# A change to a kernel

A Trainium2 kernel in raw Bass. Each change is traced through the code before it is run; then its result is given, and at the end why.

## The inputs

From the reference program:

~~~python
kernel_name = 'mk_prb_d2_jaxref_r8_669eb8'
~~~

The reference program's inputs, by name, type and shape:

~~~text
L0_attn_x: float32 [8, 256, 256]
L0_attn_Wqkv_w: float32 [288, 256]
L0_attn_Wqkv_b: float32 [288]
L0_attn_out_w: float32 [256, 256]
L0_attn_out_b: float32 [256]
L0_ffn_wq_gate: int32 [704, 256]
L0_ffn_s_gate: float32 [704]
L0_ffn_wq_up: int32 [704, 256]
L0_ffn_s_up: float32 [704]
L0_ffn_wq_down: int32 [256, 704]
L0_ffn_s_down: float32 [256]
L1_attn_wq_codes: float32 [256, 2048]
L1_attn_wq_scales: float32 [8, 2048]
L1_attn_bq: float32 [2048]
L1_attn_wk_codes: float32 [256, 2048]
L1_attn_wk_scales: float32 [8, 2048]
L1_attn_bk: float32 [2048]
L1_attn_wv_codes: float32 [256, 2048]
L1_attn_wv_scales: float32 [8, 2048]
L1_attn_bv: float32 [2048]
L1_attn_wo_codes: float32 [2048, 256]
L1_attn_wo_scales: float32 [64, 256]
L1_attn_bo: float32 [256]
L1_ffn_gate_w: float32 [16, 256]
L1_ffn_w1: float32 [16, 176, 256]
L1_ffn_w2: float32 [16, 256, 176]
L1_ffn_w3: float32 [16, 176, 256]
L1_ffn_sw1: float32 [352, 256]
L1_ffn_sw2: float32 [256, 352]
L1_ffn_sw3: float32 [352, 256]
~~~

## The kernel

This version passes the check below. Parts that the changes do not touch are left out, as marked.

~~~python
from contextlib import ExitStack
import numpy as np
import concourse.bass as bass
from concourse import mybir
F32 = mybir.dt.float32
R32 = mybir.dt.float32r
I32 = mybir.dt.int32
U32 = mybir.dt.uint32
ALU = mybir.AluOpType
ACT = mybir.ActivationFunctionType
AX = mybir.AxisListType
ds = bass.ds
P = 128
SEQS, SEQ, D = 8, 256, 256
TOKENS = SEQS * SEQ
DC = D // P
PAIR = 2 * SEQ
TURNS = TOKENS // PAIR
TP = PAIR // P
EPS = 1e-5
HEADS0, HD0 = 16, 16
QKV0 = D + 2 * HD0
HID = 704
ZERO_POINT = 128.0
HT = [min(m, HID - P) for m in range(0, HID, P)]
HEADS1, HD1 = 16, 128
FEAT = HEADS1 * HD1
BLOCK = 32
EXPERTS, INTER, SHARED = 16, 176, 352
ST = [min(m, SHARED - P) for m in range(0, SHARED, P)]
REP = P // HD0
SMALL = DC + 1 + 2 * len(HT) + 2 * HD0
TILES = TOKENS // P
MASKED = -1.0e30
class Signal:
    def __init__(self, sem, per_turn=0, head=0):
        self.sem, self.per_turn, self.head = sem, per_turn, head
    def at(self, turn, n):
        return turn * self.per_turn + (self.head + n)
def stage_layer0(nc, ctx, dram):
    QW = D + P + HD0
    V_AT = P - HD0
    def sb(name, shape, dt=F32):
        return nc.alloc_sbuf_tensor(name, shape, dt)
    def psum(name):
        return ctx.enter_context(nc.psum_tensor(name, [P, 512], F32))
    def sem(name):
        return ctx.enter_context(nc.semaphore(name))
    PC = 256
    CHUNKS = DC * FEAT // PC
    AHEAD = 4
# ... lines 52 to 60 left out
    q_both = s_both[:, :, 0:DC, :]
# ... lines 62 to 83 left out
    q3 = sb("q3", [P, 2, HEADS0 // DC, SEQ], R32)
# ... lines 85 to 103 left out
    s_gate, s_up = (small[:, DC + 1 + i * len(HT):DC + 1 + (i + 1) * len(HT)] for i in range(2))
    bv = small[:, SMALL - 2 * HD0:].rearrange("p (i d) -> p i d", i=2)
    half_gate = sb("half_gate", [P, len(HT)])
    scale_h = sb("scale_h", [P, len(HT)])
# ... lines 108 to 113 left out
    minus_half = sb("minus_half", [P, 2 * TP])
    vf = sb("vf", [P, 2, 2, HD0])
    neg_max = sb("neg_max", [P, 2, 4])
    sums = sb("sums", [P, TP, HEADS0])
# ... lines 118 to 143 left out
    DC_HEADS = HEADS0 // DC
    def heads_of(j, nj):
        return [c * DC_HEADS + j + a for a in range(nj) for c in range(DC)]
# ... lines 147 to 150 left out
    NU = len(turn_units)
    units = [(p, *u) for p in range(TURNS) for u in turn_units]
    ALL = len(units)
    group_end = [max(n for n, u in enumerate(turn_units) if u[:2] == (s, t)) for s in range(2) for t in range(2)]
    EARLY = 10
    NF = 2 * len(HT)
    front = [("xT", 0, 0), ("xT", 0, 1), ("q", 0, 0), ("q", 0, 1), ("kv", 0, 0), ("kv", 0, 1)] + [("ffn", 0, i) for i in range(EARLY)]
    SHARED_ITEMS = [("ffs", n) for n in range(2 * len(ST))] + [("close", 2 * len(ST))]
    PAIRS = [("sum", i) for i in range(TP // 2)]
    BACK = [SHARED_ITEMS + PAIRS + [("logit", 0)] for p in range(TURNS - 1)]
    BACK.append([("logit", 0)] + SHARED_ITEMS + PAIRS)
    BANKED = len(BACK[0]) - 1
    END = (TURNS - 1) * NU + 32 + len(BACK[-1])
    FFN_AT = [(3, 5, 7)] + [(1, 2, 5, 6, 7, 8, 10, 11, 12, 13, 14, 15, 16)] * (TURNS - 1)
    OUT_AT = [(14, 18, 24, 28)] + [(20, 22, 24, 28)] * (TURNS - 2) + [(17, 19, 21, 28)]
    XN1_AT = [(16, 20, 26, 30)] + [(22, 24, 26, 30)] * (TURNS - 2) + [(19, 21, 23, 30)]
    NORM_AT = [tuple(n + 1 for n in at) for at in XN1_AT]
    BACK_AT = [(32, 33, 34, 35, 36, 37, 38, 39, 40, 47)] * (TURNS - 2) + [(32, 33, 34, 35, 36, 37, 38, 39, 40, 41)] + [tuple(32 + n for n in range(len(BACK[-1])))]
    early, late = [[] for _ in range(END)], [[] for _ in range(END)]
    back_at, sums_at, ctx_at, ctx_high_at, xn1_at, ln_stats_at, ln_at = {}, {}, {}, {}, {}, {}, {}
    for p in range(TURNS):
        b = p * NU
        for n, i in zip(FFN_AT[p], range(EARLY if p == 0 else 0, NF + 1)):
            early[b + n].append(("ffn", p, i))
        if p:
            early[b + 3].append(("kv", p, 1))
        if p + 1 < TURNS:
            for half in range(2):
                ln_stats_at[b + 11 + half] = ln_at[b + 14 + half] = (p + 1, half)
            for n, item in zip((16, 16, 17, 18, 21), (("xT", p + 1, 0), ("xT", p + 1, 1), ("q", p + 1, 0), ("q", p + 1, 1), ("kv", p + 1, 0))):
                early[b + n].append(item)
        for i, (n, out, xn1_done, normed) in enumerate(zip(group_end, OUT_AT[p], XN1_AT[p], NORM_AT[p])):
# ... lines 183 to 188 left out
        for n, at in enumerate(BACK_AT[p]):
            back_at.setdefault(b + at, []).append((p, n))
    for g, item in ctx_at.items():
        early[g].append(item)
    for g in range(END):
        late[g].sort(key=lambda item: item[0] == "out")
    order = front + [i for a, b in zip(early, late) for i in a + b if i[0] != "ffn" or i[2] < NF]
    NI = len(order)
    number = {item: n for n, item in enumerate(order)}
    acted = [i for i in order if i[0] in ("xT", "q", "kv", "ctx", "norm") or (i[0] == "ffn" and i[2] % 2 == 0)]
    act_number = {item: n for n, item in enumerate(acted)}
    LAST = NI - 3
    def chunk_of(p, n):
        if p == TURNS - 1:
            return None if n in LAST_FREE or n >= CHUNKS + len(LAST_FREE) else n - sum(m < n for m in LAST_FREE)
        return None if n % 3 == 2 else n // 3 * 2 + n % 3
    LAST_FREE = (3, 9, 14, 15, 16)
    BIAS_AT = (0, 5, 5, 3)
    def ctx_before(p, i):
        return ("ctx", p, i - 1) if i else ("ctx", p - 1, TP - 1)
    def bank(item):
        return ps_m[-1 if number[item] >= LAST else number[item] % len(ps_m)]
    def back_count(p, n):
        return BANKED * p + sum(kind != "close" for kind, _ in BACK[p][:n])
    def back_bank(p, n):
        return ps_m[-1] if p == TURNS - 1 and back_count(p, n) % 2 != back_count(p, 0) % 2 else ps_b
    def stats_of(i):
        return TP + i
    qkv_parts = [(raw_qkv[:, :, 0:D], [w[:, :, 0:D] for w in w_qkv], HD0 ** -0.5),
                 (raw_qkv[:, :, D:D + P], [w[:, :, D:D + P] for w in w_qkv], 1.0),
                 (raw_qkv[:, :, D + P:], [w_v[:, :, i, :] for i in range(2)], 1.0)]
# ... lines 220 to 222 left out
    OUT_WEIGHTS, LATE_AT, LATE_LOADS = 1, 1, 6
    own = sem("dve_own")
    x_half, x_got = sem("x_half"), sem("x_got")
# ... lines 226 to 233 left out
    rstd_ok = sem("rstd_ok")
    ln_done = sem("ln_done")
    item_full = Signal(sem("item_full"))
    item_act = Signal(sem("item_act"))
    item_done = Signal(sem("item_done"), head=len(ps_m))
    q_out = [sem(f"q_out{s}") for s in range(2)]
    q3_got = [sem(f"q3_got{s}") for s in range(2)]
    s_full = Signal(sem("s_full"))
    max_ok = Signal(sem("max_ok"))
    p_ok = Signal(sem("p_ok"), head=2)
# ... lines 244 to 268 left out
    def sync(sp):
        def load_chunk(n):
            m, half, at = n // CHUNKS, n % CHUNKS // (CHUNKS // 2), n % (CHUNKS // 2) * PC
            sp.dma_start(codes[:, n % AHEAD, :], dram["w_codes"][m, half, :, at:at + PC]).then_inc(w_in[n % AHEAD].sem, 16)
            sp.dma_start(scales[:, n % AHEAD, :], dram["w_scales"][m, half, :, at:at + PC].unsqueeze(1).to_broadcast([P // BLOCK, BLOCK, PC]))\
                .then_inc(w_in[n % AHEAD].sem, 16)
        def chunk(n):
            m, half, h = n // CHUNKS, n % CHUNKS // (CHUNKS // 2), n % (CHUNKS // 2) * (PC // HD1)
            if n % 4 == 0:
                sp.dma_start(dram["xs"].rearrange("(u t p) n -> u p t n", u=4 * TURNS, p=P)[n // 4],
                             zeros[:].unsqueeze(1).to_broadcast([P, CLEARED, D])).then_inc(cleared, 16)
            sp.wait_ge(w_done, n + 1)
            for i in range(2):
                sp.dma_start(dram["w_head"][m, h:h + PC // HD1, :, i * D + half * HD1:i * D + (half + 1) * HD1].rearrange("h p n -> p h n"),
                             parts[i][:, n % 2, :].bitcast(F32).rearrange("p (h n) -> p h n", n=HD1)).then_inc(w_out[n % 2].sem, 16)
            if n + AHEAD < TURNS * CHUNKS:
                load_chunk(n + AHEAD)
        def load_x(p):
            sp.dma_start(x_in[:, p % 2, :, :], dram["x"].rearrange("(u t p) n -> u p t n", t=TP, p=P)[p]).then_inc(x_got, 16)
        def store_q(p, c):
            sp.wait_ge(item_done.sem, item_done.at(0, number["q", p, c] + 1))
            if p:
                sp.wait_ge(q3_got[1], 64 * p)
            for s in range(2):
                sp.dma_start(dram["q_scr"][s, c].rearrange("i p t -> p i t"),
                             q_both[:, :, c, s * SEQ:(s + 1) * SEQ].bitcast(F32)).then_inc(q_out[s], 16)
        def load_q(p, s):
            sp.wait_ge(q_out[s], 16 * DC * (p + 1))
            if p:
                sp.wait_ge(s_full.sem, s_full.at(0, (p - 1) * NU + (s + 1) * NU // 2))
            for c in range(DC):
                for a in range(2):
                    at = (2 * c + a) * 2 * HD0
                    sp.dma_start(q3[at:at + 2 * HD0, s].bitcast(F32).rearrange("p j t -> p (j t)"),
                                 dram["q_scr"][s, c].rearrange("i (d j) t -> (i d) (j t)", d=HD0)).then_inc(q3_got[s], 16)
        def store_normed(p):
            sp.wait_ge(item_done.sem, item_done.at(0, number["norm", p, TP - 1] + 1))
            sp.dma_start(dram["xn1"][p], xn1[:].rearrange("p t n -> p (t n)")).then_inc(xn1_out.sem, 16)
            for i in range(2):
                sp.dma_start(dram["xn1T"][2 * p + i], xn1T[i][:].bitcast(F32).rearrange("p c n -> p (c n)")).then_inc(xT_out.sem, 16)
        def store_sum(p):
            sp.wait_ge(b_done.sem, b_done.at(0, back_count(p, BACK[p].index(PAIRS[-1]) + 1)))
            sp.dma_start(dram["x1"][p], x1[p % 2][:].rearrange("p t n -> p (t n)")).then_inc(x1_out.sem, 16)
        def store_logits(p):
            sp.wait_ge(b_done.sem, b_done.at(0, back_count(p, BACK[p].index(("logit", 0)) + 1)))
            sp.dma_start(dram["logits"][p], lgT[:]).then_inc(lg_out.sem, 16)
        for half, landed in enumerate((x_half, x_got)):
            a = half * TP // 2
            sp.dma_start(x_in[:, 0, a:a + TP // 2, :], dram["x"][a * P:(a + TP // 2) * P, :].rearrange("(t p) n -> p t n", p=P))\
                .then_inc(landed, 16)
        for dst, name, landed in ((raw_qkv, "w_qkv", qkv_in), (small, "small", qkv_in), (raw_gate, "w_gate", gate_up_in),
                                  (raw_up, "w_up", gate_up_in)):
            sp.dma_start(dst[:], dram[name]).then_inc(landed, 16)
        sp.dma_start(ob[:], dram["out_b"].partition_broadcast(P)).then_inc(ob_in, 16)
        for n in range(AHEAD):
            load_chunk(n)
        late_loads = [(raw_down, "w_down"), (raw_o, "w_o"), (raw_s2, "w_s2"), (raw_gw, "w_gw"), (raw_s13, "w_s13")]
        for dst, name in late_loads:
            sp.dma_start(dst[:], dram[name]).then_inc(late_in, 16)
        sp.dma_start(s_down[:], dram["s_down"].rearrange("(a n) -> a n", a=1).partition_broadcast(P)).then_inc(late_in, 16)
        for i in range(2):
            sp.sem_inc(w_out[i].sem, 32)
        for c in range(DC):
            store_q(0, c)
        load_q(0, 0)
        load_q(0, 1)
        load_x(1)
        sp.wait_ge(zero_ok, 1)
        for g in range(ALL):
            p, n = divmod(g, NU)
            if n == 0 and p:
                load_q(p, 1)
            if n in (17, 18) and p + 1 < TURNS:
                store_q(p + 1, n - 17)
            if n == 18 and p + 1 < TURNS:
                load_q(p + 1, 0)
            if chunk_of(p, n) is not None:
                chunk(p * CHUNKS + chunk_of(p, n))
            if n == 5 and 0 < p < TURNS - 1:
                sp.wait_ge(x1_ok.sem, x1_ok.at(0, TP * p))
                load_x(p + 1)
            if n == 8 and p:
                store_normed(p - 1)
            if n == 17 and p:
                store_sum(p - 1)
            if n == 23 and p:
                store_logits(p - 1)
        sp.wait_ge(item_done.sem, item_done.at(0, number["ffn", TURNS - 1, NF - 1] + 1))
        sp.wait_ge(h_low.sem, h_low.at(0, len(HT) * TURNS))
        sp.wait_ge(cleared, 64 * TURNS)
        sp.wait_ge(x1_out.sem, x1_out.at(TURNS - 1, 0))
        for i in range(2):
            sp.wait_ge(w_out[i].sem, w_out[i].at(TURNS * CHUNKS // 2, 0))
        return store_normed, store_logits, store_sum
    def gpsimd(pool):
# ... lines 364 to 376 left out
        def inverse_root(at, k):
            roots[0] += 1
            pool.wait_ge(var_ok, roots[0])
            pool.tensor_tensor(rstd[:, at:at + k], var_eps[:, at:at + k], minus_half[:, at:at + k], ALU.pow).then_inc(rstd_ok, 1)
        def split(n):
            b, a = n % 2, n % AHEAD
            pool.wait_ge(w_in[a].sem, w_in[a].at(n // AHEAD + 1, 0))
            pool.wait_ge(w_out[b].sem, w_out[b].at(n // 2, 0))
            if n < CHUNKS:
                pool.tensor_scalar(scales[:, a, :], scales[:, a, :], HD1 ** -0.5, None, ALU.mult).then_inc(scaled, 1)
                pool.wait_ge(scaled, n + 1)
            pool.tensor_tensor(parts[0][:, b, :], codes[:, a, :], scales[:, a, :], ALU.mult).then_inc(w_own, 1)
            pool.wait_ge(w_own, 2 * n + 1)
            pool.tensor_tensor(codes[:, a, :], codes[:, a, :], scales[:, a, :], ALU.mult).then_inc(w_own, 1)
            pool.wait_ge(w_own, 2 * n + 2)
            pool.tensor_tensor(parts[1][:, b, :], codes[:, a, :], parts[0][:, b, :].bitcast(F32), ALU.subtract).then_inc(w_done, 1)
        def hidden_low(p, m):
            pool.wait_ge(h_high.sem, h_high.at(0, len(HT) * p + m + 1))
            pool.tensor_tensor(hT[1][:, m, :], gated[:, m % 2, :], hT[0][:, m, :].bitcast(F32), ALU.subtract).then_inc(h_low.sem, 1)
        def lows(items):
            for kind, p, i in items:
                if kind == "ffn" and i % 2 == 0 and i:
                    hidden_low(p, i // 2 - 1)
        def output_bias(p):
            pool.wait_ge(ln_done, TP * (p + 1))
            pool.tensor_tensor(x_in[:, p % 2], x_in[:, p % 2], ob[:].unsqueeze(1).to_broadcast([P, TP, D]), ALU.add).then_inc(biased, 1)
        def context_low(p, i):
            pool.wait_ge(ctx_high.sem, ctx_high.at(0, TP * p + i + 1))
            pool.tensor_tensor(cT[1][:, i, :, :].rearrange("p c n -> p (c n)"), ctx_f[:],
                               cT[0][:, i, :, :].rearrange("p c n -> p (c n)").bitcast(F32), ALU.subtract).then_inc(ctx_low.sem, 1)
# ... lines 407 to 413 left out
        for g in range(END):
            p, n = divmod(g, NU)
            if 0 < p < TURNS and n == BIAS_AT[p]:
                output_bias(p)
# ... lines 418 to 420 left out
                if kind == "out":
                    inverse_root(stats_of(i), 1)
            if g in ctx_high_at:
                context_low(*ctx_high_at[g])
            lows(early[g])
            if p < TURNS and chunk_of(p, n) is not None and p * CHUNKS + chunk_of(p, n) >= 2:
                split(p * CHUNKS + chunk_of(p, n))
    def scalar(act):
        act.sem_inc(p_ok.sem, 2)
        def exps(g):
            p, s, t, j, nj = units[g]
            w = (t + 1) * P
            act.wait_ge(max_ok.sem, max_ok.at(0, g + 1))
            for a, h in enumerate(heads_of(j, nj)):
                last = act.activation(probs[:, g % 3, a * w:(a + 1) * w], ps_s[g % 2][:, a * w:(a + 1) * w], ACT.Exp,
                                      bias=neg_max[:, g % 2, a:a + 1], scale=1.0,
                                      accum_out=sums[:, 2 * s + t, h:h + 1])
            last.then_inc(p_ok.sem, 1)
        def high_probs(g):
            act.wait_ge(t_full.sem, t_full.at(0, g + 1))
            if g == 0:
                act.wait_ge(down_ready, 1)
            act.wait_ge(pv_ok.sem, pv_ok.at(0, g - 1))
            act.activation(pT[0][:, g % 2, :], ps_t[:], ACT.Copy).then_inc(t_high.sem, 1)
        def high_of(item, dst, src, bias=None):
            act.wait_ge(item_full.sem, item_full.at(0, number[item] + 1))
            if bias is None:
                act.activation(dst, src, ACT.Copy).then_inc(item_act.sem, 1)
            else:
                act.activation(dst, src, ACT.Identity, bias=bias).then_inc(item_act.sem, 1)
        def shared(p, n):
            kind, i = BACK[p][n]
            at = back_count(p, n)
            if (kind == "ffs" and i % 2 == 0 and i) or kind == "close":
                m = i // 2 - 1
                act.wait_ge(b_done.sem, b_done.at(0, at))
                if m == 0:
                    for s in range(2):
                        act.wait_ge(q_out[s], min(p + 1, TURNS) * 16 * DC)
                act.activation(sT[0][:, m, :], gated_s[:, m % 2, :], ACT.Copy).then_inc(hs_high.sem, 1)
            if kind == "ffs" and i % 2 == 0:
# ... lines 462 to 465 left out
        def ffn_parts(item):
            _, p, i = item
            m = i // 2
            if i % 2 == 0 and m:
                act.wait_ge(item_done.sem, item_done.at(0, number["ffn", p, i - 1] + 1))
                if m == 1 and p:
                    act.wait_ge(item_full.sem, item_full.at(0, number["out", p - 1, TP - 1] + 1))
                act.activation(hT[0][:, m - 1, :], gated[:, (m - 1) % 2, :], ACT.Copy).then_inc(h_high.sem, 1)
            if i % 2 == 0 and i < NF:
                act.wait_ge(item_full.sem, item_full.at(0, number[item] + 1))
                act.wait_ge(h_low.sem, h_low.at(0, len(HT) * p + m - 1))
                act.activation(gated[:, m % 2, :], bank(item)[:], ACT.Tanh, scale=half_gate[:, m:m + 1]).then_inc(item_act.sem, 1)
        def early_item(item):
            kind, p, i = item
            if kind == "xT":
                high_of(item, xnT[0][:, i, :], bank(item)[:])
            if kind == "q":
                high_of(item, qT[0][:, i, :], bank(item)[:], bq[:, i:i + 1])
            if kind == "kv":
                act.wait_ge(item_full.sem, item_full.at(0, number[item] + 1))
                act.activation(k3[0:P // DC, i, 0, :], bank(item)[0:P // DC, 0:SEQ], ACT.Identity, bias=bk[0:P // DC])
                act.activation(k3[P // DC:P, i, 1, :], bank(item)[P // DC:P, 0:SEQ], ACT.Identity, bias=bk[P // DC:P])\
                    .then_inc(item_act.sem, 1)
            if kind == "ffn":
                ffn_parts(item)
        act.wait_ge(qkv_in, 32)
        for raw, (high, _), scale in qkv_parts:
            act.activation(high, raw, ACT.Copy, scale=scale).then_inc(qkv_high, 1)
        for item in front:
            if item[0] == "q" and item[2] == 0:
                act.wait_ge(const_ok, 2)
                act.activation(ident_r[:], ident[:], ACT.Copy).then_inc(consts_r, 1)
                act.activation(mask_r[:], mask_f[:], ACT.Copy).then_inc(consts_r, 1)
                act.wait_ge(small_ok, 3)
                act.wait_ge(pads_zero, 2)
            early_item(item)
        def step(g):
            if 2 <= g < ALL + 2:
                high_probs(g - 2)
            if g < ALL:
                exps(g)
            if g in ctx_high_at:
                p, i = ctx_high_at[g]
                act.wait_ge(item_done.sem, item_done.at(0, number["ctx", p, i] + 1))
                act.activation(cT[0][:, i, :, :].rearrange("p c n -> p (c n)"), ctx_f[:], ACT.Copy).then_inc(ctx_high.sem, 1)
            for item in early[g]:
                early_item(item)
            for at in back_at.get(g, ()):
                shared(*at)
            if g in sums_at:
                p, i = sums_at[g]
                act.wait_ge(rinv_ok.sem, rinv_ok.at(0, TP * p + i + 1))
                act.activation(rinv_wide[:].rearrange("p (h d) -> p h d", h=HEADS0),
                               rinv[:].unsqueeze(2).to_broadcast([P, HEADS0, HD0]), ACT.Copy).then_inc(wide_ok.sem, 1)
            if g in ctx_at:
                _, p, i = ctx_at[g]
                act.wait_ge(pv_ok.sem, pv_ok.at(0, p * NU + group_end[i] + 1))
                if p or i:
                    act.wait_ge(item_done.sem, item_done.at(0, number[ctx_before(p, i)] + 1))
                act.activation(ctx_raw[:], ps_c[:, 0:D], ACT.Copy).then_inc(item_act.sem, 1)
            for item in late[g]:
                kind, p, i = item
                if kind == "norm":
                    if i == 0:
                        act.wait_ge(xT_out.sem, xT_out.at(p, 0))
                        act.wait_ge(late_ready, len(late_parts))
                    high_of(item, xn1T[0][:, :, i * P:(i + 1) * P], bank(item)[:, 0:D].rearrange("p (c n) -> p c n", c=DC))
            if LATE_AT <= g < LATE_AT + len(late_parts):
                raw, (high, _) = late_parts[g - LATE_AT]
                if g == LATE_AT:
                    act.wait_ge(late_in, 16 * LATE_LOADS)
                    act.wait_ge(pads_zero, 3)
                act.activation(high, raw, ACT.Copy).then_inc(late_high, 1)
        for g in range(ALL):
            step(g)
        return step
    def vector(dve):
        dve.sem_inc(item_done.sem, len(ps_m))
        dve.sem_inc(t_low.sem, 1)
        dve.sem_inc(b_done.sem, 1)
        dve.sem_inc(hs_low.sem, 2)
        linked = [0]
        def count(ins):
            linked[0] += 1
            ins.then_inc(own, 1)
        def settle():
            dve.wait_ge(own, linked[0])
        def link(ins):
            count(ins)
            settle()
        def statistics(at, xs):
            for t, x in enumerate(xs):
                count(dve.bn_stats(stats[:, at + t, :], x))
            settle()
            for t in range(len(xs)):
                count(dve.bn_aggr(mv[:, at + t, :], stats[:, at + t, :]))
            settle()
            dve.tensor_scalar(var_eps[:, at:at + len(xs)], mv[:, at:at + len(xs), 1], EPS, None, ALU.add).then_inc(var_ok, 1)
        roots = [0]
        def normalise(at, xs, outs, done):
            roots[0] += 1
            dve.wait_ge(rstd_ok, roots[0])
            for t, (x, out) in enumerate(zip(xs, outs)):
                dve.tensor_scalar(out, x, mv[:, at + t, 0:1], rstd[:, at + t:at + t + 1], ALU.subtract, ALU.mult).then_inc(done, 1)
        def tiles_of(t):
            return [t[:, i, :] for i in range(TP)]
        def low_of(item, dst, src, high, bias=None):
            dve.wait_ge(item_act.sem, item_act.at(0, act_number[item] + 1))
            if bias is None:
                dve.tensor_tensor(dst, src, high.bitcast(F32), ALU.subtract).then_inc(item_done.sem, 1)
            else:
                dve.scalar_tensor_tensor(out=dst, in0=src, scalar=bias, in1=high.bitcast(F32), op0=ALU.add,
                                         op1=ALU.subtract).then_inc(item_done.sem, 1)
        def ffn_tile(item):
            _, p, i = item
# ... lines 581 to 583 left out
            if i % 2 == 0:
                dve.wait_ge(item_act.sem, item_act.at(0, act_number[item] + 1))
                dve.scalar_tensor_tensor(out=gated[:, m % 2, :], in0=gated[:, m % 2, :], scalar=1.0, in1=bank(item)[:],
                                         op0=ALU.add, op1=ALU.mult).then_inc(item_done.sem, 1)
            else:
                dve.wait_ge(item_full.sem, item_full.at(0, number[item] + 1))
                dve.wait_ge(item_done.sem, item_done.at(0, number[item]))
                dve.scalar_tensor_tensor(out=gated[:, m % 2, :], in0=bank(item)[:], scalar=scale_h[:, m:m + 1], in1=gated[:, m % 2, :],
                                         op0=ALU.mult, op1=ALU.mult).then_inc(item_done.sem, 1)
        def shared(p, n):
            kind, i = BACK[p][n]
# ... lines 595 to 619 left out
        def keys_values(item):
            s, out = item[2], bank(item)
            dve.wait_ge(item_act.sem, item_act.at(0, act_number[item] + 1))
            for c in range(DC):
                low_rows = slice(c * P // DC + 2 * HD0, (c + 1) * P // DC)
                dve.scalar_tensor_tensor(out=k3[low_rows, s, c, :], in0=out[low_rows, 0:SEQ], scalar=bk[low_rows],
                                         in1=k3[low_rows, s, c, :].bitcast(F32), op0=ALU.add, op1=ALU.subtract)
            by_part = out[:, SEQ:SEQ + 4 * HD0].rearrange("p (t i d) -> p i t d", t=2, i=2)
            link(dve.tensor_tensor(vf[:, s], by_part[:, 0], bv, ALU.add))
            link(dve.tensor_tensor(vf[:, s], vf[:, s], by_part[:, 1], ALU.add))
            v_high, v_low = (v_wide[:, i * TP * P:(i + 1) * TP * P].rearrange("p (t n) -> p t n", n=P)[:, 2 * s:2 * s + 2, V_AT:]
                             for i in range(2))
            link(dve.tensor_copy(v_high, vf[:, s]))
            dve.tensor_tensor(v_low, vf[:, s], v_high.bitcast(F32), ALU.subtract).then_inc(item_done.sem, 1)
        def early_item(item):
            kind, p, i = item
            if kind == "xT":
                low_of(item, xnT[1][:, i, :], bank(item)[:], xnT[0][:, i, :])
            if kind == "q":
                low_of(item, qT[1][:, i, :], bank(item)[:], qT[0][:, i, :], bq[:, i:i + 1])
            if kind == "kv":
                keys_values(item)
            if kind == "ffn":
                ffn_tile(item)
        def context(item):
            _, p, i = item
            dve.wait_ge(item_full.sem, item_full.at(0, number[item] + 1))
            dve.wait_ge(item_act.sem, item_act.at(0, act_number[item] + 1))
            if p or i:
                dve.wait_ge(ctx_low.sem, ctx_low.at(0, TP * p + i))
            dve.tensor_tensor(ctx_f[:], bank(item)[:, 0:D], ctx_raw[:], ALU.mult).then_inc(item_done.sem, 1)
        def residual(item):
            _, p, i = item
            dve.wait_ge(item_full.sem, item_full.at(0, number[item] + 1))
            link(dve.tensor_tensor(both_f[:], bank(item)[:, D:2 * D], s_down[:], ALU.mult))
            dve.tensor_tensor(both_f[:], bank(item)[:, 0:D], both_f[:], ALU.add).then_inc(item_done.sem, 1)
        def residual_sum(item):
            _, p, i = item
            dve.wait_ge(item_done.sem, item_done.at(0, number[item] + 1))
            if i == 0:
                dve.wait_ge(biased, p + 1)
                if p >= 2:
                    dve.wait_ge(x1_out.sem, x1_out.at(p - 1, 0))
            dve.tensor_tensor(x1[p % 2][:, i, :], x_in[:, p % 2, i, :], both_f[:], ALU.add).then_inc(x1_ok.sem, 1)
            dve.wait_ge(x1_ok.sem, x1_ok.at(0, TP * p + i + 1))
            statistics(stats_of(i), [x1[p % 2][:, i, :]])
# ... lines 666 to 673 left out
        dve.tensor_scalar(var_eps[:, 0:TP], mv[:, 0:TP, 1], EPS, None, ALU.add).then_inc(var_ok, 1)
        normalise(0, tiles_of(x_in[:, 0]), tiles_of(xn), ln_done)
        for n, (raw, (high, low), scale) in enumerate(qkv_parts):
            dve.wait_ge(qkv_high, n + 1)
            dve.scalar_tensor_tensor(out=low, in0=raw, scalar=scale, in1=high.bitcast(F32), op0=ALU.mult, op1=ALU.subtract)\
                .then_inc(qkv_ready, 1)
        dve.wait_ge(qkv_in, 32)
        dve.tensor_scalar(bq, bq, HD0 ** -0.5, None, ALU.mult).then_inc(small_ok, 1)
        dve.tensor_scalar(half_gate[:], s_gate, 0.5, None, ALU.mult).then_inc(small_ok, 1)
        dve.wait_ge(small_ok, 2)
        dve.tensor_tensor(scale_h[:], half_gate[:], s_up, ALU.mult).then_inc(small_ok, 1)
        dve.wait_ge(small_ok, 3)
        for item in front:
# ... lines 687 to 691 left out
        def step(g):
            if g < ALL:
                nh = DC * units[g][4]
                dve.wait_ge(s_full.sem, s_full.at(0, g + 1))
                dve.tensor_reduce(neg_max[:, g % 2, 0:nh], ps_s[g % 2][:].rearrange("p (h k) -> p h k", h=nh), AX.X,
                                  ALU.max, negate=True).then_inc(max_ok.sem, 1)
            if 2 <= g < ALL + 2:
                dve.wait_ge(t_high.sem, t_high.at(0, g - 1))
                dve.tensor_tensor(pT[1][:, g % 2, :], ps_t[:], pT[0][:, g % 2, :].bitcast(F32), ALU.subtract)\
                    .then_inc(t_low.sem, 1)
            for item in late[g - 1] if g else ():
                if item[0] == "out":
                    residual_sum(item)
            if g in sums_at:
                p, i = sums_at[g]
                dve.wait_ge(p_ok.sem, p_ok.at(0, p * NU + group_end[i] + 1))
                dve.reciprocal(rinv[:], sums[:, i, :]).then_inc(rinv_ok.sem, 1)
            if g in xn1_at:
                p, i = xn1_at[g]
                if i == 0:
                    dve.wait_ge(xn1_out.sem, xn1_out.at(p, 0))
                normalise(stats_of(i), [x1[p % 2][:, i, :]], [xn1[:, i, :]], norm1_ok.sem)
            if g in ln_at:
                p, half = ln_at[g]
                own_half = slice(half * TP // 2, (half + 1) * TP // 2)
                normalise(half * TP // 2, tiles_of(x_in[:, p % 2])[own_half], tiles_of(xn)[own_half], ln_done)
            for item in early[g]:
                early_item(item)
            for at in back_at.get(g, ()):
                shared(*at)
            if g in ln_stats_at:
                p, half = ln_stats_at[g]
                dve.wait_ge(x_got, 16 + 16 * p)
                statistics(half * TP // 2, tiles_of(x_in[:, p % 2])[half * TP // 2:(half + 1) * TP // 2])
            if g in ctx_at:
                context(ctx_at[g])
            for item in late[g]:
                kind, p, i = item
                if kind == "out":
                    residual(item)
                if kind == "norm":
                    low_of(item, xn1T[1][:, :, i * P:(i + 1) * P],
                           bank(item)[:, 0:D].rearrange("p (c n) -> p c n", c=DC), xn1T[0][:, :, i * P:(i + 1) * P])
            if g == 0:
                dve.wait_ge(late_in, 16 * LATE_LOADS)
                dve.tensor_scalar(w_down[:], raw_down[:], ZERO_POINT, None, ALU.subtract).then_inc(down_ready, 1)
            if LATE_AT < g <= LATE_AT + len(late_parts):
                n = g - LATE_AT - 1
                raw, (high, low) = late_parts[n]
                dve.wait_ge(late_high, n + 1)
                dve.tensor_tensor(low, raw, high.bitcast(F32), ALU.subtract).then_inc(late_ready, 1)
# ... lines 743 to 745 left out
    def tensor(pe):
        pe.sem_inc(pv_ok.sem, 2)
        def product3(out, lhs, rhs, start, stop):
            for n, (i, j) in enumerate(((0, 0), (0, 1), (1, 0))):
                last = pe.matmul(out, lhs[i], rhs[j], start=start and n == 0, stop=stop and n == 2, skip_group_check=True)
            return last
        def shared(p, n):
# ... lines 753 to 755 left out
            if n == 0:
                if p == 0:
                    pe.wait_ge(late_ready, len(late_parts))
                pe.wait_ge(item_done.sem, item_done.at(0, number["norm", p, TP - 1] + 1))
            if BACK[p][n] == ("sum", 0):
                pe.wait_ge(hs_low.sem, hs_low.at(0, len(ST) * (p + 1)))
# ... lines 762 to 778 left out
        def begin(item):
            if number[item] >= LAST:
                pe.wait_ge(item_done.sem, item_done.at(0, number[item]))
            else:
                pe.wait_ge(item_done.sem, item_done.at(0, number[item] + 1 - len(ps_m)))
            return bank(item)
        def full(last):
            last.then_inc(item_full.sem, 1)
        def scores(g):
# ... lines 788 to 792 left out
            if t == 0 and j == 0:
                pe.wait_ge(item_done.sem, item_done.at(0, number["kv", p, s] + 1))
                pe.wait_ge(q3_got[s], 64 * (p + 1))
            pe.wait_ge(p_ok.sem, p_ok.at(0, g - 1))
            by_head = out[:].rearrange("p (h k) -> p h k", h=nh)
            pe.matmul(by_head[:, :, t * P:w], ident_r[:], mask_r[:].unsqueeze(1).to_broadcast([P, nh, P]), start=True, stop=False, skip_group_check=True)
            for a in range(nj):
                last = pe.matmul(out[:, a * DC * w:(a + 1) * DC * w].rearrange("p (c k) -> p c k", c=DC),
                                 q3[:, s, j + a, t * P:(t + 1) * P], k3[:, s, :, 0:w],
                                 start=False, stop=(a == nj - 1), skip_group_check=True)
            last.then_inc(s_full.sem, 1)
        def transposes(g):
            pe.wait_ge(p_ok.sem, p_ok.at(0, g + 1))
            pe.wait_ge(t_low.sem, t_low.at(0, g))
            for b in range(4):
                last = pe.transpose(ps_t[:, b * P:(b + 1) * P], probs[:, g % 3, b * P:(b + 1) * P], ident[:])
            last.then_inc(t_full.sem, 1)
# ... lines 810 to 825 left out
        def item_work(item):
# ... lines 827 to 836 left out
            if item == ("q", p, 0):
                pe.wait_ge(item_done.sem, item_done.at(0, number["xT", p, DC - 1] + 1))
            if kind == "norm":
                pe.wait_ge(norm1_ok.sem, norm1_ok.at(0, TP * p + i + 1))
# ... lines 841 to 847 left out
            if kind == "xT":
                for t in range(TP):
                    if i == 0:
                        pe.wait_ge(ln_done, TP * p + t + 1)
                    last = pe.transpose(out[:, t * P:(t + 1) * P], xn[:, t, i * P:(i + 1) * P], ident[:])
            if kind == "q":
# ... lines 854 to 887 left out
        def warm(n):
            for i in range(n):
                pe.matmul(ps_b[:, 0:P], ident[:], ident[:], start=True, stop=True, skip_group_check=True)
        pe.wait_ge(const_ok, 1)
        warm(24)
        for item in front:
# ... lines 894 to 896 left out
        def step(g):
            if g < ALL:
                scores(g)
            if 2 <= g < ALL + 2:
                transposes(g - 2)
            for item in early[g]:
                if item[0] != "ffn" or item[2] < NF:
                    item_work(item)
            for at in back_at.get(g, ()):
                shared(*at)
            if 3 <= g < ALL + 3:
                context(g - 3)
            for item in late[g]:
                item_work(item)
# ... lines 911 to 921 left out
W_HEAD = 2 * D
REST = 2 * P // 4
SHORT = INTER - P
TOP_K = 2
SLOT_TILES = (TOP_K * TOKENS + EXPERTS * (P - 1)) // P
CLEARED = -(-SLOT_TILES // (4 * TURNS))
SLOTS = CLEARED * 4 * TURNS * P
def stage_second(nc, ctx, dram, layer):
    H = HEADS1
    G = TURNS * H
    FIRST_EXPERT = 16
    FIRST_ROUTE = 3
    LAST_ROUTE = FIRST_ROUTE + 8
    RANK_STEP = FIRST_ROUTE + 3
    RING = 4
    UP = DC * 2 * INTER
    DOWN = 2 * D
    V_PIECES = ((0, 2), (2, 6), (6, 10), (10, H))
    O_PIECES = ((0, 4), (4, 8), (8, 12), (12, H))
    def phase(n):
        kind = "XDHU"[n % 4]
        j = (n - {"X": 0, "U": 3, "H": 6, "D": 9}[kind]) // 4
        return (kind, j) if 0 <= j < SLOT_TILES else (None, 0)
    def slot(g, i):
        return 12 * ((g - FIRST_EXPERT) // 2) + 6 * (g % 2) + i
    FLUSH = {(0, 0): (1,), (0, 1): (2,), (0, 3): (3,), (0, 5): (4,), (1, 0): (5,), (1, 1): (6,), (1, 2): (7,), (1, 3): (8,),
             (1, 4): (9,), (1, 5): (10,), (2, 0): (11, 12), (2, 1): (13, 14), (2, 2): (15, 16, 17)}
    assert layer["steps"] + 18 == layer["flushed"]
    def flush(step, g, i):
        for n in FLUSH.get((g, i), ()):
            step(layer["steps"] + n)
    def sb(name, shape, dt=F32):
        return nc.alloc_sbuf_tensor(name, shape, dt)
    def sem(name):
        return ctx.enter_context(nc.semaphore(name))
# ... lines 957 to 1003 left out
    before = sb("before", [P, P], R32)
# ... lines 1005 to 1022 left out
    SLOT_BANK = (ps_s[0], ps_s[1], bank_q, bank_q, ps_t[1], ps_t[1], ps_s[0], ps_s[1], ps_s[0], ps_s[1], bank_k, ps_t[1])
    def slot_bank(n):
        return SLOT_BANK[n % 12]
# ... lines 1026 to 1028 left out
    x_got = [sem(f"xa_got{i}") for i in range(2)]
# ... lines 1030 to 1034 left out
    s_full, max_ok, exp_ok, rinv_ok, p_ok = sem("sa_full"), sem("maxa_ok"), sem("exp_ok"), sem("rinv_aok"), sem("pa_ok")
# ... lines 1036 to 1056 left out
        def load_head(g):
            sp.dma_start(w_qk[g % 2][:].bitcast(F32), dram["w_head"][0:2, g % H].rearrange("m p n -> p m n")).then_inc(w_got[g % 2], 16)
        def load_x(u):
            for i in range(2):
                sp.dma_start(xT[u % 2][i][:].bitcast(F32).rearrange("p c n -> p (c n)"), dram["xn1T"][2 * u + i]).then_inc(x_got[u % 2], 16)
        def resident(to, m, h0, h1, got):
            for i in range(2):
                for c in range(DC):
                    at = i * D + c * HD1
                    sp.dma_start(to[i][:, c, h0 * HD1:h1 * HD1].bitcast(F32).rearrange("p (h n) -> p h n", n=HD1),
                                 dram["w_head"][m, h0:h1, :, at:at + HD1].rearrange("h p n -> p h n")).then_inc(got, 16)
        def load_up(j):
            if j >= 2:
                sp.wait_ge(up_ok, j - 1)
            e = sp.value_load(expert[0:1, j:j + 1], min_val=0, max_val=EXPERTS - 1)
            sp.dma_start(raw_up[:, j % 2, :], dram["we_up"][ds(e, 1)].rearrange("o p n -> (o p) n")).then_inc(up_got[j % 2], 16)
        def load_down(j):
            if j >= 2:
                sp.wait_ge(down_ok, j - 1)
            e = sp.value_load(expert[0:1, j:j + 1], min_val=0, max_val=EXPERTS - 1)
            sp.dma_start(raw_down[:, j % 2, :], dram["we_down"][ds(e, 1)].rearrange("o p n -> (o p) n")).then_inc(down_got[j % 2], 16)
        def load_rows(j):
            if j >= 3:
                sp.wait_ge(ex_full, j - 2)
            sp.dma_start(xs[:, j % 3, :], dram["xs"].rearrange("(t p) n -> t p n", p=P)[j]).then_inc(xs_got[j % 3], 16)
        def after_slot(n):
            kind, j = phase(n)
            if kind == "X" and j + 3 < SLOT_TILES:
                load_rows(j + 3)
            if kind == "U" and j + 2 < SLOT_TILES:
                load_up(j + 2)
            if kind == "D":
                sp.wait_ge(y_ok, j + 1)
                sp.dma_start(dram["ys"].rearrange("(t p) n -> t p n", p=P)[j], ys[:, j % 2, :]).then_inc(y_out[j % 2], 16)
                if j + 2 < SLOT_TILES:
                    load_down(j + 2)
        def store(u):
            sp.dma_start(dram["out"].rearrange("(u t p) n -> u p t n", t=TP, p=P)[u], xe[:, u * TP:(u + 1) * TP, :]).then_inc(x2_out, 16)
# ... lines 1095 to 1189 left out
        def gather(t):
            for k in range(TOP_K):
                pool.indirect_dma_start(ex[k][:, t % RING, :], None, dram["ys"],
                                        bass.IndirectOffsetOnAxis(ap=slots[k][:, t:t + 1], axis=0))\
                    .then_inc(ex_got[k][t % RING], 16)
# ... lines 1195 to 1215 left out
    def _(act):
# ... lines 1217 to 1219 left out
        def weight_high(j):
            act.wait_ge(up_got[j % 2], 16 * (j // 2 + 1))
            if j >= 2:
                act.wait_ge(u_full, j - 1)
            act.activation(we_up[0][:, j % 2, :], raw_up[:, j % 2, :], ACT.Copy).then_inc(up_high, 1)
# ... lines 1225 to 1242 left out
        def take_v(g):
            a = g % 2
            act.wait_ge(v_full, g + 1)
            act.activation(v[0][:, 2 * a:2 * a + 2, :].rearrange("p t n -> p (t n)"), (bank_k, bank_q)[a][:], ACT.Copy)\
                .then_inc(v_high, 1)
        for g in range(G + 1):
            now, back, odd, h = g < G, g >= 1, g % 2, g % H
            E = FIRST_EXPERT <= g < G
# ... lines 1251 to 1306 left out
    def _(dve):
# ... lines 1308 to 1310 left out
        def low(dst, src, high, bias, signal):
            dve.scalar_tensor_tensor(out=dst, in0=src, scalar=bias, in1=high.bitcast(F32), op0=ALU.add,
                                     op1=ALU.subtract).then_inc(signal, 1)
# ... lines 1314 to 1336 left out
        def take_v(g):
            a = g % 2
            dve.wait_ge(v_high, g + 1)
            dve.tensor_tensor(v[1][:, 2 * a:2 * a + 2, :].rearrange("p t n -> p (t n)"), (bank_k, bank_q)[a][:],
                              v[0][:, 2 * a:2 * a + 2, :].rearrange("p t n -> p (t n)").bitcast(F32), ALU.subtract)\
                .then_inc(v_done, 1)
        steps = [0]
        def link(ins):
            steps[0] += 1
            ins.then_inc(own, 1)
            dve.wait_ge(own, steps[0])
        def flat(t):
            return t[:].rearrange("p t e -> p (t e)")
        def wide(t):
            return t.unsqueeze(2).to_broadcast([P, TILES, EXPERTS])
# ... lines 1352 to 1354 left out
        def best(k, part):
            if part == 0:
                link(dve.tensor_reduce(weight[k][:], chance[:], AX.X, ALU.max))
                link(dve.tensor_tensor(work[0][:], chance[:], wide(weight[k][:]), ALU.is_equal))
                link(dve.tensor_tensor(work[1][:], work[0][:], falling_w, ALU.mult))
            else:
                link(dve.tensor_reduce(row[:], work[1][:], AX.X, ALU.max))
                link(dve.tensor_tensor(masks[k][:], falling_w, wide(row[:]), ALU.is_equal))
        def tile_sums(src, dst, d):
            link(dve.tensor_copy(dst[:, 0:d, :], src[:, 0:d, :]))
            link(dve.tensor_tensor(dst[:, d:, :], src[:, d:, :], src[:, 0:TILES - d, :], ALU.add))
        def expert_sums(a, b, d):
            link(dve.tensor_copy(b[:, 0:d], a[:, 0:d]))
            link(dve.tensor_tensor(b[:, d:], a[:, d:], a[:, 0:EXPERTS - d], ALU.add))
        def places(k):
            link(dve.tensor_tensor(work[0][:], masks[k][:], rank[:], ALU.mult))
            link(dve.tensor_reduce(place[:], work[0][:], AX.X, ALU.add))
            dve.tensor_copy(slots[k][:], place[:]).then_inc(slots_ok, 1)
            dve.wait_ge(slots_ok, k + 1)
        def take_logits():
            dve.wait_ge(turned, 1)
            link(dve.tensor_copy(lg_high[:], ps_lg[:, :, 0, :]))
            dve.tensor_tensor(lg[:], lg_high[:], ps_lg[:, :, 1, :], ALU.add).then_inc(lg_taken, 1)
# ... lines 1378 to 1436 left out
        for g in range(G + 2):
            now, back, odd, h = g < G, 1 <= g <= G, g % 2, g % H
            E = FIRST_EXPERT <= g < G
# ... lines 1440 to 1470 left out
            if now:
                for s in range(2):
                    dve.wait_ge(s_full, 2 * g + s + 1)
                    dve.tensor_reduce(neg_max[:, s, :], ps_s[s][:].rearrange("p (t k) -> p t k", t=2), AX.X, ALU.max,
                                      negate=True).then_inc(max_ok, 1)
# ... lines 1476 to 1502 left out
    def _(pe):
        def product3(out, lhs, rhs, start, stop):
            for n, (i, j) in enumerate(((0, 0), (0, 1), (1, 0))):
                last = pe.matmul(out, lhs[i], rhs[j], start=start and n == 0, stop=stop and n == 2, skip_group_check=True)
            return last
        def project(out, g, m, signal):
            for c in range(DC):
                w = [w_qk[g % 2][:, m, i * D + c * HD1:i * D + (c + 1) * HD1] for i in range(2)]
                last = product3(out[:], w, [x[:, c, :] for x in xT[g // H % 2]], c == 0, c == DC - 1)
            last.then_inc(signal, 1)
# ... lines 1513 to 1528 left out
        def released(n):
            kind, j = phase(n)
            if kind == "X":
                pe.wait_ge(ex_low, j + 1)
            if kind == "U":
                pe.wait_ge(h_ok, 2 * (j + 1))
            if kind == "H":
                pe.wait_ge(h_low, 2 * (j + 1))
            if kind == "D":
                pe.wait_ge(y_ok, j + 1)
# ... lines 1539 to 1568 left out
        for g in range(G + 2):
            now, back, odd, h = g < G, 1 <= g <= G, g % 2, g % H
            E = FIRST_EXPERT <= g < G
# ... lines 1572 to 1646 left out
            if now:
# ... lines 1648 to 1650 left out
                for s in range(2):
# ... lines 1652 to 1657 left out
                    for t in range(2):
                        last = product3(ps_s[s][:, t * SEQ:(t + 1) * SEQ],
                                        [x[:, (2 * s + t) * P:(2 * s + t + 1) * P] for x in qT],
                                        [x[:, s * SEQ:(s + 1) * SEQ] for x in kT], True, True)
                    last.then_inc(s_full, 1)
                if E and odd:
                    expert_phase(slot(g, 4))
# ... lines 1665 to 1701 left out
def program(nc, dram):
# ... lines 1703 to 1711 left out
    ):
        dram[name] = nc.dram_tensor("d_" + name, shape, dt, kind="Internal").ap()
# ... lines 1714 to 1716 left out
_OUTS = [((8, 256, 256), "float32")]
def kernel(**inputs):
# ... lines 1719 to 1725 left out
    def tiled(w, at, padding):
        tiles = _np.stack([w[a:a + P] for a in at], 1)
        tiles[0:at[-2] + P - at[-1], -1] = padding
        return tiles
    def doubled(w):
        out = _np.zeros((EXPERTS, P, 2 * D), w.dtype)
        out[:, :, 0:D] = w[:, 0:P]
        out[:, 0:SHORT, D:] = out[:, REST:REST + SHORT, D:] = w[:, P:]
        return out
# ... lines 1735 to 1737 left out
    laid = {
        "x": g("L0_attn_x").reshape(TOKENS, D),
        "w_qkv": chunked(_np.concatenate([wqkv[:, 0:D], _np.tile(wqkv[:, D:D + HD0], (1, REP)), wqkv[:, D + HD0:]], 1)),
        "small": _np.concatenate([bqkv[0:D].reshape(DC, P).T, _np.tile(bqkv[D:D + HD0], REP).reshape(P, 1),
                                  *[_np.stack([g(f"L0_ffn_s_{n}")[at:at + P] for at in HT], 1) for n in ("gate", "up")],
                                  _np.tile(bqkv[D + HD0:], (P, 2))], 1),
# ... lines 1744 to 1758 left out
    arrays, dram = {}, {}
    for name, a in laid.items():
        a = _np.ascontiguousarray(a)
        arrays[f"in_{name}"] = a
        dram[name] = nc.dram_tensor(f"in_{name}", a.shape, _mybir.dt.from_np(a.dtype), kind="ExternalInput").ap()
    shape, dtype = _OUTS[0]
    out = nc.dram_tensor("out_0", shape, _mybir.dt.from_np(_np.dtype(dtype)), kind="ExternalOutput").ap()
# ... lines 1766 to 1770 left out
~~~

## The check

Each version is built for the chip and then run in the instruction-level simulator with its race detector on. The run must end, and the outputs must be finite and agree with the reference within bounds. A version can fail by a data race, a semaphore race, a deadlock, NaN or inf, wrong values, a read of memory that it has not written, or a refusal by the build. The simulator fills memory that was never written with NaN and refuses most reads of bytes that still belong to an earlier tile.

## Change 1, to the kernel above

~~~diff
--- before.py
+++ after.py
@@ -285,22 +285,6 @@
                 load_chunk(n + AHEAD)
         def load_x(p):
             sp.dma_start(x_in[:, p % 2, :, :], dram["x"].rearrange("(u t p) n -> u p t n", t=TP, p=P)[p]).then_inc(x_got, 16)
-        def store_q(p, c):
-            sp.wait_ge(item_done.sem, item_done.at(0, number["q", p, c] + 1))
-            if p:
-                sp.wait_ge(q3_got[1], 64 * p)
-            for s in range(2):
-                sp.dma_start(dram["q_scr"][s, c].rearrange("i p t -> p i t"),
-                             q_both[:, :, c, s * SEQ:(s + 1) * SEQ].bitcast(F32)).then_inc(q_out[s], 16)
-        def load_q(p, s):
-            sp.wait_ge(q_out[s], 16 * DC * (p + 1))
-            if p:
-                sp.wait_ge(s_full.sem, s_full.at(0, (p - 1) * NU + (s + 1) * NU // 2))
-            for c in range(DC):
-                for a in range(2):
-                    at = (2 * c + a) * 2 * HD0
-                    sp.dma_start(q3[at:at + 2 * HD0, s].bitcast(F32).rearrange("p j t -> p (j t)"),
-                                 dram["q_scr"][s, c].rearrange("i (d j) t -> (i d) (j t)", d=HD0)).then_inc(q3_got[s], 16)
         def store_normed(p):
             sp.wait_ge(item_done.sem, item_done.at(0, number["norm", p, TP - 1] + 1))
             sp.dma_start(dram["xn1"][p], xn1[:].rearrange("p t n -> p (t n)")).then_inc(xn1_out.sem, 16)
@@ -328,20 +312,11 @@
         sp.dma_start(s_down[:], dram["s_down"].rearrange("(a n) -> a n", a=1).partition_broadcast(P)).then_inc(late_in, 16)
         for i in range(2):
             sp.sem_inc(w_out[i].sem, 32)
-        for c in range(DC):
-            store_q(0, c)
-        load_q(0, 0)
-        load_q(0, 1)
+        sp.wait_ge(ln_done, TP)
         load_x(1)
         sp.wait_ge(zero_ok, 1)
         for g in range(ALL):
             p, n = divmod(g, NU)
-            if n == 0 and p:
-                load_q(p, 1)
-            if n in (17, 18) and p + 1 < TURNS:
-                store_q(p + 1, n - 17)
-            if n == 18 and p + 1 < TURNS:
-                load_q(p + 1, 0)
             if chunk_of(p, n) is not None:
                 chunk(p * CHUNKS + chunk_of(p, n))
             if n == 5 and 0 < p < TURNS - 1:
@@ -436,6 +411,22 @@
                                       bias=neg_max[:, g % 2, a:a + 1], scale=1.0,
                                       accum_out=sums[:, 2 * s + t, h:h + 1])
             last.then_inc(p_ok.sem, 1)
+        def store_q(p, c):
+            act.wait_ge(item_done.sem, item_done.at(0, number["q", p, c] + 1))
+            if p:
+                act.wait_ge(q3_got[1], 64 * p)
+            for s in range(2):
+                act.dma_start(dram["q_scr"][s, c].rearrange("i p t -> p i t"),
+                             q_both[:, :, c, s * SEQ:(s + 1) * SEQ].bitcast(F32)).then_inc(q_out[s], 16)
+        def load_q(p, s):
+            act.wait_ge(q_out[s], 16 * DC * (p + 1))
+            if p:
+                act.wait_ge(s_full.sem, s_full.at(0, (p - 1) * NU + (s + 1) * NU // 2))
+            for c in range(DC):
+                for a in range(2):
+                    at = (2 * c + a) * 2 * HD0
+                    act.dma_start(q3[at:at + 2 * HD0, s].bitcast(F32).rearrange("p j t -> p (j t)"),
+                                 dram["q_scr"][s, c].rearrange("i (d j) t -> (i d) (j t)", d=HD0)).then_inc(q3_got[s], 16)
         def high_probs(g):
             act.wait_ge(t_full.sem, t_full.at(0, g + 1))
             if g == 0:
@@ -499,6 +490,11 @@
                 act.wait_ge(small_ok, 3)
                 act.wait_ge(pads_zero, 2)
             early_item(item)
+            if item[0] == "kv":
+                store_q(0, item[2])
+            if item == ("ffn", 0, 4):
+                load_q(0, 0)
+                load_q(0, 1)
         def step(g):
             if 2 <= g < ALL + 2:
                 high_probs(g - 2)
@@ -536,6 +532,13 @@
                     act.wait_ge(late_in, 16 * LATE_LOADS)
                     act.wait_ge(pads_zero, 3)
                 act.activation(high, raw, ACT.Copy).then_inc(late_high, 1)
+            p, n = divmod(g, NU)
+            if n in (18, 19) and p + 1 < TURNS:
+                store_q(p + 1, n - 18)
+            if n == 21 and p + 1 < TURNS:
+                load_q(p + 1, 0)
+            if n == 1 and 0 < p < TURNS:
+                load_q(p, 1)
         for g in range(ALL):
             step(g)
         return step
~~~

### Trace

Step 1. The hunks in order:
- SP loses the definitions `store_q` and `load_q`.
- The SP prologue loses two `store_q` and two `load_q` calls. It gains `sp.wait_ge(ln_done, TP)` before `load_x(1)`.
- The SP loop loses `load_q(p, 1)` at n=0, `store_q` at n=17 and 18, and `load_q(p + 1, 0)` at n=18.
- `scalar` gains both functions on ACT, touching `q_both`, `q_scr`, `q3`, `q_out`, `q3_got`, `item_done` and `s_full`.
- The ACT front gains a store after each "kv" item and both loads after ("ffn", 0, 4).
- The end of ACT's `step` gains stores at n=18 and 19, a load of half 0 at n=21, and a load of half 1 at n=1.

Step 2. Sizes. TURNS = 2048/512 = 4 and DC = 2. A scores unit fills 512 columns: 4 heads of 128 at t=0 (4 units), or 2 heads of 256 at t=1 (8 units). That gives 12 units per sequence, NU=24 and ALL=96. `turn_units` itself is not printed, but `(s + 1) * NU // 2` fits sequence 0 occupying n=0..11.

Step 3. Legality and names. The Trainium skill's page on DMA says plain copies issued from ACT are HWDGE, as from SP. The operands are SBUF and DRAM with the same access patterns as before, and `.bitcast(F32)` avoids a cast. All semaphores are enclosing-scope names. `item[2]` at kv is 0, then 1, which matches c in range(DC).

Step 4. First trip of the stores. Front numbers are xT 0,1; q 2,3; kv 4,5. After kv 0, ACT waits for `number["q",0,0] + 1` = 3 items plus the head. DVE reaches q 0 by `low_of`, whose wait is on `item_act` from ACT's q 0 activation, issued earlier. Could ACT wait on a DVE instruction that needs a later ACT one? DVE's items up to q 1 need only ACT's items up to q 1, and both lie before the stores. No cycle forms there.

Step 5. Do the stores read finished bytes? Issue order on ACT would not show that its activation has completed. However, DVE's low write follows `item_act`, and its `item_done` increment follows that write. The store's `item_done` wait therefore covers both the high part from ACT and the low part from DVE.

Step 6. First trip of the loads. Each `q_out[s]` receives 16 from c=0 and 16 from c=1. `load_q(0, s)` waits for 32, the full total, so no partial DMA count can meet it, and DMA completion order does not matter. Rows at = 0, 32, 64, 96 cover all 128 partitions of `q3`. PE waits for 64, which is four DMAs, before its scores. PE's front does not reach scores, so ACT can get to ffn 4. The PE and DVE front bodies are partly left out, but the printed item waits follow one order.

Step 7. Middle trip, turn 0 into turn 1. q (1,0) and q (1,1) are early items at g=17 and 18. ACT stores them at the ends of g=18 and g=19. At g=18 it waits for DVE's q at g=17, which needs PE and ACT work of steps up to 17. At g=19 the same holds one step later. Both follow `early_item` on ACT, so the awaited activation is already issued. SP helps DVE through `xn1_out` and `xT_out`, stored at n=8, and SP now waits on fewer things than before.

Step 8. DRAM reuse of `q_scr`. A store for turn 1 waits `q3_got[1]` at 64, so the s=1 loads of turn 0 are complete. What protects the s=0 loads? PE waited for `q3_got[0]` ≥ 64 before `s_full`. DVE then gave `max_ok`, and ACT passed `exps(0)` through that wait long before g=18. That chain orders the s=0 loads as well.

Step 9. `q3` reuse. At g=21, `load_q(1, 0)` waits `s_full` ≥ 12, so every turn 0 read of half 0 is finished. At g=25, `load_q(1, 1)` waits `s_full` ≥ 24. PE needs half 0 at g=24, and ACT issues it at the end of g=21 without needing PE at g=24. PE needs half 1 at g=36, eleven steps after its issue. ACT's `exps(24)` comes after the g=21 load, so the delayed issue closes no cycle.

Step 10. `q_both` has two later writers. The next q activation is at g=41, and `sT` apparently shares `s_both` (its definition is left out). In `shared(0, 2)` at g=34, ACT writes `sT[0][:, 0]` after waiting `q_out[s]` ≥ 32 only, although turn 1's stores bring the total to 64. Is that too low a count? After the change, ACT itself waited `q_out[0]` ≥ 64 at g=21 and `q_out[1]` ≥ 64 at g=25, inside `load_q`. Those waits precede g=34 in ACT's own stream. For p=1 and p=2 the same holds at 96 and 128. The q activation at g=41 is covered too, and DVE's low write follows `item_act`.

Step 11. Last trip. Turn 3's stores are at g=66 and 67, with waits of `q3_got[1]` ≥ 192. The half 1 load for turn 2 was issued at g=49, so that is met. `load_q(3, 0)` is at g=69 and `load_q(3, 1)` at g=73, with `q_out` ≥ 128. For g ≥ 96, p=4, and `p + 1 < TURNS` and `0 < p < TURNS` are both false. Rebinding p and n at the end of `step` affects no later line of it.

Step 12. `load_x(1)` now runs earlier. It adds 16 to `x_got`, which the first load also raised. Could DVE's opening wait on `x_got` be met by the wrong load? `ln_done` reaches 4 only after `normalise(0, ...)` of all four tiles, which follows the statistics on the first load. The added wait closes that. The opening DVE lines are left out. The target `x_in[:, 1]` has no earlier printed user; the allocation lines are left out. The wait cannot hang on SP, since the x, weight, chunk and late loads are issued before it.

Step 13. What else did SP's removed waits order? Chunks use `w_done`, `w_out` and `w_in`; clears use `zero_ok`; `load_x(p + 1)` uses `x1_ok`; the stores of results use `item_done` and `b_done`. None takes q's waits as its guard. At the end, SP waits for item_done of ("ffn", 3, 11), at g=87. DVE reaches it only past `s_full` for g=84, where PE waited for `q3_got[1]` ≥ 256. The last q DMAs are thus ordered before SP leaves the stage.

Step 14. Weighing. No cycle, uncovered reuse or ambiguous count was found. The riskiest new access is the `sT` write over `q_both` under the low wait in `shared`, and ACT's own `act.wait_ge(q_out[s], 16 * DC * (p + 1))` in `load_q` closes it. Next comes the earlier `load_x(1)`, closed by `sp.wait_ge(ln_done, TP)`. What stays open is only the left-out allocation and front lines. The forecast is that the version passes.

Verdict before the run: it passes the check (chance of passing: 90 in 100).

### Result

The version passed the check.

## Why change 1 passed

A near version failed with a semaphore race:

~~~text
SemaphoreRace: SP (I-75) increments semaphore 102:x_got from 16 to 32 and is not ordered after DVE (I-6479)'s wait for it >= 16, which can be met by SP (I-53) (incremented it to 16) and also by this update: on hardware the wait may pass after either.
~~~

From that version to this one:

~~~diff
--- before.py
+++ after.py
@@ -313,4 +313,5 @@
         for i in range(2):
             sp.sem_inc(w_out[i].sem, 32)
+        sp.wait_ge(ln_done, TP)
         load_x(1)
         sp.wait_ge(zero_ok, 1)
~~~

It could break most easily at `load_x(1)`. In the old kernel SP first ran `store_q(0, c)` and so waited for the q items in `item_done`. Those follow PE's transposes, which wait on `ln_done`, and DVE first raises `ln_done` in its opening `normalise(0, ...)`, which comes after it has read the first x load. Moving the stores to ACT takes that order away from SP.

The near version lacks only `sp.wait_ge(ln_done, TP)`. Its message names the result: SP (I-75) takes `x_got` from 16 to 32, unordered after DVE's wait (I-6479) for 16, which SP (I-53) is meant to meet. The rule comes from the message: a wait that a later update can also meet is a race when that update is ordered neither after the wait nor after the updates that the wait counted. The DMA page agrees that two DMAs in flight on one semaphore can fill each other's count, so on a chip DVE could pass before the first load has fully landed (not run).

With the line, SP issues `load_x(1)` only after four `ln_done` increments, all behind DVE's wait. Elsewhere ACT's `act.wait_ge(q_out[s], 16 * DC * (p + 1))` and its `s_full` wait keep `q_both` and `q3` ordered.

The trace in hindsight. The forecast was right. Step 12 decided it: it asked whether the wrong load could meet DVE's opening `x_got` wait and closed that with the `ln_done` wait, the very line the near version lacks. It rested on DVE's left-out opening; the near version's message confirms a DVE wait for `x_got` >= 16. Step 14 ranked the `sT` write riskiest; the near run shows `load_x(1)` is where the order fails without its line. Steps 2, 6 and 10 leaned on left-out lines (`turn_units`, the front bodies, `sT` sharing `s_both`). The pass agrees with them but does not show the allocation.

To carry over. When DMA stores are moved off a queue, check which later DMAs on that queue were ordered by the removed waits, above all one that raises a semaphore another engine still waits on at a lower count.
